# A change to a kernel

A Trainium2 kernel in raw Bass. Each change is traced through the code before it is run; then its result is given, and at the end why.

## The inputs

From the reference program:

~~~python
kernel_name = 'mk_metaformer_d1_conv_nchw128_570e5f'
~~~

The reference program's inputs, by name, type and shape:

~~~text
x: float32 [32, 128, 110, 110]
L0_conv_conv_w: float32 [1, 128, 7, 7]
L0_conv_conv_b: float32 [1]
L0_conv_bn_g: float32 [1]
L0_conv_bn_b: float32 [1]
L0_conv_bn_m: float32 [1]
L0_conv_bn_v: float32 [1]
L0_conv_w_qkv: float32 [384, 128]
L0_conv_b_qkv: float32 [384]
L0_conv_w_o: float32 [128, 128]
L0_conv_b_o: float32 [128]
L0_conv_ln1_g: float32 [128]
L0_conv_ln1_b: float32 [128]
L0_conv_w1: float32 [256, 128]
L0_conv_b1: float32 [256]
L0_conv_w2: float32 [128, 256]
L0_conv_b2: float32 [128]
L0_conv_ln2_g: float32 [128]
L0_conv_ln2_b: float32 [128]
L0_ffn_gate_w: float32 [64, 128]
L0_ffn_gate_b: float32 [64]
L0_ffn_weight1: float32 [64, 129, 512]
L0_ffn_weight2: float32 [64, 513, 128]
~~~

## The kernel

This version passes the check below. Parts that the changes do not touch are left out, as marked.

~~~python
import numpy as np
import concourse.bass as bass
from concourse import mybir
from contextlib import ExitStack
F32 = mybir.dt.float32
BF16 = mybir.dt.bfloat16
U32 = mybir.dt.uint32
ALU = mybir.AluOpType
ACT = mybir.ActivationFunctionType
AX = mybir.AxisListType
C = 128
H = 110
NPIX = H * H
NLOADS = 25
TAPS, DIL, PAD = 7, 5, 15
NTAP = TAPS * TAPS
KTOK = 768
NCH = KTOK // 128
HALF = KTOK // 2
# ... lines 20 to 26 left out
ROWS = NPIX + KTOK
NEG = -1.0e30
FAR = 3.0e7
GROUPS = -(-H // 4)
XRING = 5
# ... lines 32 to 38 stand in the diff
C_IOTA = C_SH + H + 2 * PAD
C_HROW = C_IOTA + 128
C_W = C_HROW + H
C_TH = C_W + 1
C_S1 = C_TH + 8
C_RAMP = C_S1 + 1
NCONST = C_RAMP + 7
# ... lines 46 to 68 left out
        self.eng, self.it, self.products = eng, it, {}
# ... lines 70 to 74 left out
class Own:
    def __init__(self, eng, sem, k, per, before=0):
        self.eng, self.sem, self.per, self.before, self.n = eng, sem, per, before, 0
        self.times = k.times if isinstance(k, Round) else lambda per: k * per
    def step(self, ins):
        ins.then_inc(self.sem, 1)
        self.n += 1
    def wait(self):
        self.eng.wait_ge(self.sem, self.times(self.per) + (self.before + self.n))
    def link(self, ins):
        self.step(ins)
        self.wait()
    def pad(self):
        assert self.n < self.per, self.n
        self.eng.sem_inc(self.sem, self.per - self.n)
def bc(ap, shape, at):
    return ap.unsqueeze(at).broadcast_to(shape)
# ... lines 92 to 100 left out
def hold(eng, sem):
    eng.sem_inc(sem, 1)
def token_phase(nc, B, io, scr, outer):
    ctx = ExitStack()
    with ctx:
        def sb(name, shape, dt=F32):
            return ctx.enter_context(nc.sbuf_tensor(name, shape, dt))
        sem = outer["sem"]
        K = outer["K"]
        lists = outer["lists"]
        ident = K[:, C_ID:C_ID + 128]
        onesH = K[0:H, C_ONE:C_ONE + H]
        table = scr["table"]
        glog = scr["glog"]
        current = scr["current"]
# ... lines 116 to 127 left out
        identb = sb("identb", [128, 128], BF16)
        XR = [sb(f"XR{i}", [C, 4 * H]) for i in range(XRING)]
# ... lines 130 to 137 stand in the diff
            sb(n, [128, 6]) for n in ("rowf", "curf", "pix", "stok", "qtok", "sd", "rs", "bh")]
        pixi, rowi, curi = [sb(n, [128, 6], U32) for n in ("pixi", "rowi", "curi")]
# ... lines 140 to 145 left out
        eqx = sb("eqx", [H, H + 1])
        need = sb("need", [H, 1])
# ... lines 148 to 158 stand in the diff
        bs = sb("bs", [128, 6, 6])
        mx, mr = [sb(n, [128, 48]) for n in ("mx", "mr")]
# ... lines 161 to 177 left out
        QP, KP = [pmem[:, 768 + 1152 * i:1920 + 1152 * i].bitcast(BF16).rearrange("p (a n) -> p a n", a=3)
                  for i in range(2)]
# ... lines 180 to 185 stand in the diff
            return ps[:, :, 0:HALF].rearrange("p a (t c) -> p a t c", c=C)
        def six(t):
# ... lines 188 to 193 left out
        x_in = [sem(f"x_in{i}") for i in range(XRING)]
        x_per = [16 * len(range(i, GROUPS, XRING)) for i in range(XRING)]
        y_stored = [sem(f"y_stored{b}") for b in range(5)]
# ... lines 197 to 202 left out
        S = {n: sem(n) for n in names}
        max_in = [sem(f"max_in{i}") for i in range(2)]
        def at(k, per, n):
            return k[0].times(per) + (k[1] * per + n)
        def number(k):
            return k[0].it + k[1]
        def rounds(eng, one):
# ... lines 210 to 217 left out
            for n in range(B, B + 3):
                it = Round(eng, n)
                one(it, *images(n, it))
        def tap_rows(i):
            d = DIL * i - PAD
# ... lines 223 to 237 stand in the diff
            loads = [(K[:, :], io["const"]), (WG[:, 0:NTAP], io["conv_w"]), (WG[:, NTAP:MAPS], io["gateT"]), (Wqkv[:, :], io["wqkvT"]),
                     (Wo[:, :], io["woT"]), (W1[:, :], io["w1T"]),
# ... lines 240 to 256 left out
            def load(k, g):
                before = g - XRING if g >= XRING else GROUPS - 1 - (GROUPS - 1 - g) % XRING - GROUPS
                sp.wait_ge(S["rows_ready"], at(k, GROUPS, GROUPS + before + 1))
                m = min(4, H - 4 * g)
                sp.dma_start(XR[g % XRING][:, 0:m * H],
                             io["x"][bass.ds(number(k), 1), :, 4 * g * H:(4 * g + m) * H].rearrange("a c n -> (a c) n")
                             ).then_inc(x_in[g % XRING], 16)
            def copy_rows(k, one_back):
                if one_back is not None:
                    sp.wait_ge(S["table_stored"], at(one_back, 16, 16))
                    hold(sp, outer["sp_held"])
                for b in range(5):
                    sp.wait_ge(y_stored[b], at(k, 16, 16))
                    hold(sp, outer["sp_held"])
# ... lines 271 to 281 stand in the diff
                sp.dma_start(glog[bass.ds(number(k) // 2, 1), b * BR * H:(b + 1) * BR * H, bass.ds(number(k) & 1, 1), :
                                  ].rearrange("o (h w) a e -> w (o h a) e", w=H),
                             PG[:, b * BR:(b + 1) * BR, NTAP:MAPS]).then_inc(S["g_stored"], 16)
            def one(it, kn, kd, kl, ka, kp):
                if kn is not None:
                    for g in range(XRING):
                        load(kn, g)
# ... lines 289 to 304 stand in the diff
                    sp.wait_ge(S["x1_ready"], at(ka, 1, 1))
                    hold(sp, outer["sp_held"])
                    sp.dma_start(table[bass.ds(ka[0].times(ROWS) + (ka[1] * ROWS + NPIX), KTOK), :].rearrange("(t p) c -> p t c", p=128),
# ... lines 308 to 313 left out
            for b in range(5):
                sp.wait_ge(y_stored[b], B * 16)
# ... lines 316 to 320 left out
        def _(pool):
            def one(it, kn, kd, kl, ka, kp):
# ... lines 323 to 337 left out
                if kd is not None:
                    pool.wait_ge(S["row_stats"], at(kd, 4, 4))
                    for b in range(5):
                        rows = slice(b * BR, (b + 1) * BR)
                        nc.gpsimd.tensor_tensor(PG[:, rows, NTAP:MAPS], PG[:, rows, NTAP:MAPS],
                                                bc(gsc[:, rows], [H, BR, E], 2), ALU.mult).then_inc(S["g_scaled"], 1)
                if kl is not None:
                    for b in range(5):
                        pool.wait_ge(y_stored[b], at(kl, 16, 16))
                    pool.wait_ge(S["rows_known"], at(kl, 1, 1))
# ... lines 348 to 379 left out
        def _(act):
# ... lines 381 to 384 left out
            def one(it, kn, kd, kl, ka, kp):
                own = Own(act, act_own, it, ACT_PER)
                def dense(g):
                    n = min(4, H - 4 * g)
                    act.wait_ge(S["rows_ready"], at(kn, GROUPS, GROUPS + g + 1))
                    if kd is not None and (g == 0 or (4 * g + n - 1) // BR > (4 * g - 1) // BR):
                        act.wait_ge(y_stored[(4 * g + n - 1) // BR], at(kd, 16, 16))
                    a_.activation(XT[:, 4 * g:4 * g + n, :], PD[g % 2][0:H, 0:n * C].rearrange("p (a c) -> p a c", a=n),
                                  ACT.Copy).then_inc(S["xt_copied"], 1)
                    a_.activation(PG[:, 4 * g:4 * g + n, :], PO[g % 2][0:H, 0:n * MAPS].rearrange("p (a m) -> p a m", a=n),
                                  ACT.Copy).then_inc(S["pg_copied"], 1)
                def turned(n):
# ... lines 397 to 399 left out
                    a_.activation(TT[:, :, :], halves(PS[1]), ACT.Copy).then_inc(S["tt_ready"], 1)
                def root(n):
                    act.wait_ge(S["u_var"], at(ka, 3, n))
                    a_.activation(sd[:, :], mv[:, :, 1], ACT.Sqrt, bias=eps[:, 1:2]).then_inc(S["sd3"], 1)
                def spread_rows(first, last):
                    for h in range(first, last):
                        ins = a_.activation(XT[:, h, :], XT[:, h, :], ACT.Identity, bias=Bn[:, h:h + 1], scale=A1[:, h:h + 1])
                        if h % BR == BR - 1:
                            ins.then_inc(S["y_rows"], 1)
# ... lines 409 to 414 left out
                def heads_out(g):
# ... lines 416 to 420 left out
                    a_.activation(OE[g % 2], PD[g % 2][:, 0:HALF], ACT.Copy).then_inc(S["o_copied"], 1)
                if kd is not None:
                    act.wait_ge(S["row_stats"], at(kd, 4, 1))
                    a_.activation(t1[:, :], var[:, :], ACT.Sqrt, bias=eps[0:H, 0:1]).then_inc(S["row_roots"], 1)
                    act.wait_ge(S["conv_ready"], at(kd, 1, 1))
                    own.link(a_.activation(t0[:, :], PO[0][0:H, 0:H], ACT.Gelu, bias=bna[0:H, 2:3], scale=bna[0:H, 1:2]))
                    if kl is not None:
                        act.wait_ge(S["mask_ready"], at(kl, 2, 1))
                    a_.activation(imp[:, :], t0[:, :], ACT.Exp, scale=-1.0).then_inc(S["row_roots"], 1)
                    act.wait_ge(S["row_stats"], at(kd, 4, 3))
                    a_.activation(t0[:, :], gsc[:, :], ACT.Sqrt, bias=eps[0:H, 1:2]).then_inc(S["row_roots"], 1)
                    spread_rows(0, ROWS_IN_MAX // 3)
                if ka is not None:
# ... lines 434 to 436 left out
                for n in range(48):
# ... lines 438 to 441 left out
                    if ka is not None:
# ... lines 443 to 447 left out
                        a_.activation(PR[n % 4][:, :, :], halves(PS[n % 2]), ACT.Exp).then_inc(S["exp_done"], 1)
# ... lines 449 to 452 left out
                if kn is not None and kd is not None:
                    act.wait_ge(S["g_stored"], at(kd, 80, 80))
# ... lines 455 to 460 stand in the diff
                        act.wait_ge(S["tq_ps"], at(kl, 1, 1))
                        if ka is not None:
                            act.wait_ge(S["wo_ps"], at(ka, 1, 1))
                        a_.activation(TT[:, :, :], halves(PS[1]), ACT.Copy).then_inc(S["tq_ready"], 1)
                    if ka is not None and g == WO_AT + 3:
                        root(1)
                    if kl is not None and g == QK_AT + 1:
                        act.wait_ge(S["qk_ps"], at(kl, 2, 1))
                        a_.activation(F[0].rearrange("p (a n) -> p a n", a=2), halves(PS[0]), ACT.Identity, bias=bna[:, 3:4],
                                      scale=0.25).then_inc(S["qk_copied"], 1)
                        act.wait_ge(S["qk_ps"], at(kl, 2, 2))
                        a_.activation(F[1].rearrange("p (a n) -> p a n", a=2), halves(PS[1]), ACT.Identity, bias=bcol[:, 1:2]
                                      ).then_inc(S["qk_copied"], 1)
                    if ka is not None and g == TURN3_AT + 1:
                        turned(2)
                    if ka is not None and g == H_AT + 1:
                        for b in range(2):
                            act.wait_ge(S["h_ps"], at(ka, 2, b + 1))
                            a_.activation(HT[b][:, :, :], halves(PS[b]), ACT.Relu, bias=bcol[:, 2 + b:3 + b]
                                          ).then_inc(S["h_ready"], 1)
# ... lines 481 to 499 left out
        def _(dve):
            v = nc.vector
            once = Own(dve, dve_own, 0, 0)
# ... lines 503 to 505 left out
            once.step(v.memset(negt[:, :], NEG))
            once.step(v.memset(gbase[:, :], 0.0))
            once.step(v.memset(gstep[:, :], 1.0))
            once.step(v.memset(cbase[:, :], 0.0))
            once.step(v.memset(V[:, :, :, :], 0.0))
# ... lines 511 to 516 stand in the diff
            once.link(v.scalar_tensor_tensor(WGc[:, :], PO[0][:, 0:MAPS], -1.0 / C, WG[:, :], ALU.mult, ALU.add))
            dve.wait_ge(bn_root, 1)
            once.link(v.reciprocal(bna[:, 1:2], bna[:, 0:1]))
            once.link(v.tensor_tensor(bna[:, 1:2], bna[:, 1:2], bnp[:, 1:2], ALU.mult))
            once.link(v.tensor_tensor(bna[:, 2:3], bnp[:, 0:1], bnp[:, 3:4], ALU.subtract))
# ... lines 522 to 526 left out
            dve.sem_inc(S["setup_done"], 1)
            def one(it, kn, kd, kl, ka, kp):
                own = Own(dve, dve_own, it, DVE_PER, before=DVE_PER)
                link, step = own.link, own.step
                def dense(g):
                    n = min(4, H - 4 * g)
                    dve.wait_ge(S["xt_copied"], at(kn, GROUPS, g + 1))
                    for h in range(4 * g, 4 * g + n):
                        step(v.bn_stats(ST[:, h, :], XT[:, h, :]))
                def stats(src):
                    for c in range(NCH):
                        step(v.bn_stats(bs[:, c, :], src[:, c, :]))
# ... lines 539 to 546 stand in the diff
                def variance():
                    own.wait()
                    step(v.tensor_tensor(mean[:, :], ST[:, :, 1], ST[:, :, 4], ALU.add))
                    step(v.tensor_tensor(t0[:, :], ST[:, :, 1], ST[:, :, 4], ALU.subtract))
                    link(v.tensor_tensor(var[:, :], ST[:, :, 2], ST[:, :, 5], ALU.add))
# ... lines 552 to 555 left out
                    v.tensor_tensor(var[:, :], var[:, :], t0[:, :], ALU.add).then_inc(S["row_stats"], 1)
                def root_inverse():
                    dve.wait_ge(S["row_roots"], at(kd, 3, 1))
                    dve.wait_ge(S["pg_copied"], at(kd, GROUPS, GROUPS))
                    v.reciprocal(r[:, :], t1[:, :]).then_inc(S["row_stats"], 1)
                def importance():
# ... lines 562 to 569 left out
                    v.tensor_tensor(gsc[:, :], t1[:, :], var[:, :], ALU.mult).then_inc(S["row_stats"], 1)
                def gate_factor():
                    dve.wait_ge(S["row_roots"], at(kd, 3, 3))
                    link(v.reciprocal(t1[:, :], t0[:, :]))
                    v.tensor_tensor(gsc[:, :], A1[:, :], t1[:, :], ALU.mult).then_inc(S["row_stats"], 1)
# ... lines 575 to 583 left out
                def narrow(i):
# ... lines 585 to 590 left out
                    if i == SEARCH - 1:
                        dve.sem_inc(S["thr_ready"], 1)
                def masks():
                    step(v.tensor_scalar(eqx[:, 0:H], imp[:, :], thr[:, 0:1], None, ALU.is_equal))
                    link(v.tensor_scalar(gt[:, :], imp[:, :], thr[:, 0:1], None, ALU.is_gt))
                    v.tensor_reduce(eqx[:, H:H + 1], gt[:, :], AX.X, ALU.add).then_inc(S["mask_ready"], 1)
                def scale_parts():
                    link(v.tensor_copy(sp3[:, 0, :], s[:, :]))
                    link(v.tensor_tensor(u1, s[:, :], sp3[:, 0, :], ALU.subtract))
# ... lines 600 to 635 stand in the diff
                    link(v.tensor_copy(lst[:, :], PO[0][:, 0:30]))
                    step(v.tensor_tensor(stok[:, :], lst[:, 12:18], lst[:, 18:24], ALU.add))
                    link(v.scalar_tensor_tensor(pix[:, :], lst[:, 6:12], float(H), lst[:, 0:6], ALU.mult, ALU.add))
# ... lines 639 to 651 left out
                    v.tensor_scalar(gstep[:, :], gstep[:, :], -1.0, 2.0 * ROWS, ALU.mult, ALU.add).then_inc(S["rows_known"], 1)
                def max_parts(half):
# ... lines 654 to 659 left out
                    v.tensor_tensor(m3[:, 2, cols], mr[:, cols], m3[:, 1, cols], ALU.subtract).then_inc(S["max_parts"], 1)
# ... lines 661 to 676 left out
                def split(n, parts):
                    dve.wait_ge(S["qk_copied"], at(kl, 2, n + 1))
# ... lines 679 to 682 left out
                def values():
                    dve.wait_ge(S["v_ps"], at(kl, 1, 1))
                    v.tensor_copy(V[:, :, :, 0:HD].rearrange("p (a t) h d -> p a t h d", a=2),
                                  thirds(PS[0]).rearrange("p a t (h d) -> p a t h d", d=HD)).then_inc(S["v_ready"], 1)
                def heads_out(g):
# ... lines 688 to 690 left out
                    if g:
                        dve.wait_ge(S["o_ready"], at(ka, 4, g))
                    link(v.reciprocal(rd[:, :, :], pv[:, :, :, HD]))
                    v.tensor_tensor(U[:, 3 * half:3 * half + 3, 64 * hg:64 * hg + 64].rearrange("p t (j d) -> p t j d", d=HD),
                                    pv[:, :, :, 0:HD], bc(rd[:, :, :], [128, 3, 4, HD], 3), ALU.mult
                                    ).then_inc(S["o_ready"], 1)
                def residual(ready):
# ... lines 698 to 700 left out
                    dve.sem_inc(S["u_var"], 1)
                def norm(gi, n):
                    dve.wait_ge(S["sd3"], at(ka, 3, n))
                    link(v.reciprocal(rs[:, :], sd[:, :]))
                    for c in range(NCH):
                        step(v.tensor_scalar(U[:, c, :], U[:, c, :], mv[:, c, 0:1], rs[:, c:c + 1], ALU.subtract, ALU.mult))
                    own.wait()
                    if gi is not None:
                        link(v.tensor_tensor(U[:, :, :], U[:, :, :], bc(brow[:, gi, :], [128, NCH, C], 1), ALU.mult))
# ... lines 710 to 723 stand in the diff
                        gate_factor()
                    if ka is not None:
                        dve.wait_ge(S["max_ps"], at(ka, 48, n + 1))
                        v.tensor_reduce(mx[:, n:n + 1], halves(PS[n % 2]), AX.XY, ALU.max).then_inc(S["max_read"], 1)
                        if n == HALF_AT:
# ... lines 729 to 734 left out
                for i in range(SEARCH):
# ... lines 736 to 739 left out
                    if kl is not None:
                        if i == 0:
# ... lines 742 to 750 stand in the diff
                if ka is not None:
                    heads_out(2)
                    heads_out(3)
# ... lines 754 to 759 stand in the diff
                    if ka is not None and g == WO_AT + 4:
                        norm(0, 1)
# ... lines 762 to 770 stand in the diff
                    if ka is not None and g == W2_AT + 4:
                        norm(2, 2)
                        link(v.tensor_tensor(U[:, :, :], U[:, :, :], bc(brow[:, 3, :], [128, NCH, C], 1), ALU.add))
# ... lines 774 to 776 left out
                        dve.sem_inc(S["u_var"], 1)
                    if ka is not None and g == W2_AT + 7:
                        norm(None, 3)
                        dve.sem_inc(S["u_ready"], 1)
# ... lines 781 to 787 left out
        def _(pe):
            t = nc.tensor
            pe.sem_inc(S["rows_ready"], GROUPS)
            pe.wait_ge(wloaded, NLOADS * 16)
            t.matmul(PO[0][:, 0:MAPS], K[:, C_ONE:C_ONE + 128], WG[:, :], start=True, stop=True).then_inc(wsummed, 1)
            pe.wait_ge(S["setup_done"], 1)
            def one(it, kn, kd, kl, ka, kp):
                def dense(g):
                    pe.wait_ge(x_in[g % XRING], at(kn, x_per[g % XRING], 16 * (g // XRING + 1)))
                    if g >= 2:
                        pe.wait_ge(S["xt_copied"], at(kn, GROUPS, g - 1))
                        pe.wait_ge(S["pg_copied"], at(kn, GROUPS, g - 1))
                    for j in range(min(4, H - 4 * g)):
                        xs = XR[g % XRING][:, j * H:(j + 1) * H]
                        t.transpose(PD[g % 2][0:H, j * C:(j + 1) * C], xs, ident)
                        ins = t.matmul(PO[g % 2][0:H, j * MAPS:(j + 1) * MAPS], xs, WGc[:, :], start=True, stop=True)
                    ins.then_inc(S["rows_ready"], 1)
                def conv(first, last):
                    for n in range(first, min(last, NTAP)):
# ... lines 807 to 810 left out
                        ins = t.matmul(PO[0][0:H, lo:hi], K[0:H, C_SH + DIL * j:C_SH + DIL * j + H],
                                       PG[:, lo + d:hi + d, i * TAPS + j], start=(n == 0), stop=(n == NTAP - 1))
                        if n == NTAP - 1:
                            ins.then_inc(S["conv_ready"], 1)
                def totals(i):
                    m = 7 if i < SEARCH - 1 else 1
# ... lines 817 to 825 stand in the diff
                        pe.wait_ge(S["aoh_ready"], at(kl, NA, b + 1))
                        if b == 0:
                            pe.wait_ge(S["ranks_ready"], at(kl, 1, 1))
                            if kd is not None:
# ... lines 830 to 836 stand in the diff
                        ins = t.transpose(ps[:, c // 3, (c % 3) * 128:(c % 3) * 128 + 128], src[:, c, :], ident)
                    ins.then_inc(inc, 1)
# ... lines 839 to 858 left out
                def weigh(m):
                    g, kc = m // 6, m % 6
                    pe.wait_ge(S["exp_done"], at(ka, 48, 2 * m + 2))
                    if kc == 0 and g >= 2:
                        pe.wait_ge(S["o_ready"], at(ka, 4, g - 1))
# ... lines 864 to 867 left out
                def turn_heads(g):
                    pe.wait_ge(S["o_copied"], at(ka, 4, g + 1))
# ... lines 870 to 878 stand in the diff
                        pe.wait_ge(S["sel_lg_ready"], at(kp, 1, 1))
                        pe.wait_ge(S["tt_ready"], at(kp, 3, 3))
                    pe.wait_ge(S["v_ready"], at(ka, 1, 1))
                    pe.wait_ge(S["qk_copied"], at(ka, 2, 2))
                for n in range(48):
                    if ka is not None:
                        h, q = n // 6, n % 6
                        if n >= 2:
                            pe.wait_ge(S["max_read"], at(ka, 48, n - 1))
                        for a in range(2):
                            ins = t.matmul(PS[n % 2][:, a, 0:HALF], QS[0:KROWS, h, q * 128:(q + 1) * 128],
                                           KS[0:KROWS, h, a * HALF:(a + 1) * HALF], start=True, stop=True)
# ... lines 891 to 900 stand in the diff
                    pe.wait_ge(max_in[0], at(ka, 48, 48))
                for n in range(48):
# ... lines 903 to 909 stand in the diff
                    g, kc = m // 6, m % 6
                    if n < 2:
# ... lines 912 to 923 left out
                    if n % 2 and m >= 1:
                        weigh(m - 1)
                        if m % 6 == 2 and m >= 8:
# ... lines 927 to 938 stand in the diff
                        turn(U, PS[1], S["tt_ps"])
                        add_bias(PS[0], 1)
                    if ka is not None and g == WO_AT:
# ... lines 942 to 946 left out
                    if kl is not None and g == QK_AT:
                        pe.wait_ge(S["tq_ready"], at(kl, 1, 1))
                        if ka is not None:
                            pe.wait_ge(S["u_var"], at(ka, 3, 1))
                        project(PS[0], Wqkv[:, 0:C], S["qk_ps"])
                        project(PS[1], Wqkv[:, C:2 * C], S["qk_ps"])
                    if kl is not None and g == V_AT:
                        pe.wait_ge(S["qk_copied"], at(kl, 2, 1))
                        add_bias(PS[0], 0)
                        project_rows(PS[0], Wqkv[:, 2 * C:3 * C], S["v_ps"])
                    if ka is not None and g == TURN3_AT:
                        pe.wait_ge(S["u_ready"], at(ka, 2, 1))
                        if kl is not None:
                            pe.wait_ge(S["qk_copied"], at(kl, 2, 2))
                        turn(TK, PS[1], S["tt_ps"])
                    if ka is not None and g == H_AT:
                        pe.wait_ge(S["tt_ready"], at(ka, 3, 2))
                        if kl is not None:
                            pe.wait_ge(S["v_ready"], at(kl, 1, 1))
                        project(PS[0], W1[:, 0:C], S["h_ps"])
                        project(PS[1], W1[:, C:2 * C], S["h_ps"])
                    if ka is not None and g == W2_AT:
                        pe.wait_ge(S["h_ready"], at(ka, 2, 2))
# ... lines 970 to 976 left out
                    if ka is not None and g == TURN4_AT:
                        pe.wait_ge(S["u_ready"], at(ka, 2, 2))
                        turn(U, PS[1], S["tt_ps"])
                    if ka is not None and g == LG_AT:
                        pe.wait_ge(S["tt_ready"], at(ka, 3, 3))
                        for c in range(NCH):
                            ins = t.matmul(PS[0][:, 0, c * E:(c + 1) * E], TT[:, c // 3, (c % 3) * 128:(c % 3) * 128 + 128],
                                           WG[:, NTAP:MAPS], start=True, stop=True)
                        ins.then_inc(S["sel_lg_ps"], 1)
                    if kn is not None:
                        dense(g)
            rounds(pe, one)
def pick_phase(nc, B, io, scr, outer):
    ctx = ExitStack()
    with ctx:
        def sb(name, shape, dt=F32):
            return ctx.enter_context(nc.sbuf_tensor(name, shape, dt))
# ... lines 994 to 996 left out
        K, topv, rows, PT, gb = outer["K"], outer["topv"], outer["rows"], outer["PT"], outer["gb"]
# ... lines 998 to 1015 left out
        S = {n: sem("pick_" + n) for n in """turned l_filled max_ready exp_done idx_ready var_ready sd_ready
            scale_ready scaled summed""".split()}
        at = lambda k, per, n: k * per + n
        PER = 60
# ... lines 1020 to 1057 left out
        def _(act):
            a_ = nc.scalar
            act.sem_inc(S["l_filled"], len(pt))
# ... lines 1061 to 1103 left out
        def _(dve):
            v = nc.vector
            once = Own(dve, own_sem, 0, PER)
# ... lines 1107 to 1114 left out
            def places(own, i, u):
                link, step = own.link, own.step
                link(v.max_index(mi[:, :], mval[u][:, :], L[u][:, :]))
                link(v.tensor_copy(rf[:, :], mi[:, :]))
                link(v.tensor_scalar(rf[:, :], rf[:, :], pbase[:, 0:1], None, ALU.add))
                step(v.tensor_scalar(pbase[:, :], pbase[:, :], 2.0 * ROWS, None, ALU.add))
                step(v.tensor_copy(rows[:, bass.ds(i * TOPE, TOPE)], rf[:, :]))
                v.tensor_copy(ri[u][:, :], rf[:, :]).then_inc(S["idx_ready"], 1)
            def moments(own, j, u):
# ... lines 1124 to 1134 left out
                dve.sem_inc(S["var_ready"], 1)
# ... lines 1136 to 1162 left out
        def _(pe):
            t_ = nc.tensor
            pe.sem_inc(S["turned"], GRING)
# ... lines 1166 to 1193 left out
def expert_phase(nc, B, io, scr, outer):
    ctx = ExitStack()
    with ctx:
        def sb(name, shape, dt=F32):
            return ctx.enter_context(nc.sbuf_tensor(name, shape, dt))
        sem = outer["sem"]
        K, PT = outer["K"], outer["PT"]
# ... lines 1201 to 1215 left out
        S = {n: sem("ex_" + n) for n in "b1_in b2_in b1_turned b1_ready picked h_ps h_biased h_ready o_ps o_ready stored0 stored1".split()}
# ... lines 1217 to 1228 left out
        def _(pool):
            pool.dma_start(B2[:, :, :], io["weight2"][:, HID, :].rearrange("(g j) c -> j g c", j=4)).then_inc(S["b2_in"], 16)
            for g in range(NG):
                pool.wait_ge(S["o_ready"], g + 1)
# ... lines 1233 to 1238 left out
        def _(dve):
            v = nc.vector
            v.tensor_copy(four[:, :, :], bc(K[0:4, C_ID:C_ID + 4], [4, 4, 32], 2)).then_inc(S["picked"], 1)
# ... lines 1242 to 1246 left out
            def biased(g):
                dve.wait_ge(S["h_ps"], g + 1)
                if g >= 2:
                    dve.wait_ge(S["h_ready"], g - 1)
# ... lines 1251 to 1254 left out
            def result(g):
# ... lines 1256 to 1258 left out
                v.tensor_copy(OS[g % 2][:, :], psO[g % 2][:, 0:C]).then_inc(S["o_ready"], 1)
# ... lines 1260 to 1265 left out
        def _(act):
            act.dma_start(B1[:, :], io["weight1"][:, C, :]).then_inc(S["b1_in"], 16)
            for g in range(NG):
# ... lines 1269 to 1271 left out
                nc.scalar.activation(HG[g % 2][:, :, :, :], HB[g % 2][:, :, :, :], ACT.Gelu).then_inc(S["h_ready"], 1)
        @block.tensor
        def _(pe):
# ... lines 1275 to 1291 left out
            def output(g):
                pe.wait_ge(w2_in[g % NW], 64 * (g // NW + 1))
                pe.wait_ge(S["h_ready"], g + 1)
                if g >= 2:
                    pe.wait_ge(S["o_ready"], g - 1)
# ... lines 1297 to 1309 left out
def finish_phase(nc, B, io, scr, outer):
    ctx = ExitStack()
    with ctx:
        def sb(name, shape, dt=F32):
            return ctx.enter_context(nc.sbuf_tensor(name, shape, dt))
        sem = outer["sem"]
        K, topv, rows, lists = outer["K"], outer["topv"], outer["rows"], outer["lists"]
# ... lines 1317 to 1329 left out
        S = {n: sem("sc_" + n) for n in """loaded diag_ready spread_ps eq_ready sums_ps rows_ready scattered
            tokens_in tokens_out tokens_done turned copied0 copied1 copied2""".split()}
        at = lambda k, per, n: k * per + n
        PER = 60
# ... lines 1334 to 1349 left out
        OPERANDS_AT, EQ_AT, EL_AT, SUM_AT, ADD_AT = 6, 7, 11, 12, 20
# ... lines 1351 to 1370 left out
        def _(pool):
            pool.sem_inc(S["tokens_done"], 1)
# ... lines 1373 to 1377 left out
            def one(i, more):
# ... lines 1379 to 1397 left out
                pool.sem_inc(S["tokens_done"], 1)
# ... lines 1399 to 1403 left out
        def _(act):
            for r in range(RING):
                act.sem_inc(f_out[r], 16)
            for part in (0, 2):
                act.sem_inc(S[f"copied{part}"], 1)
# ... lines 1409 to 1427 left out
        def _(dve):
            v = nc.vector
            dve.sem_inc(S["copied1"], 1)
# ... lines 1431 to 1445 left out
            def earlier(own):
# ... lines 1447 to 1450 left out
                dve.sem_inc(S["eq_ready"], 1)
            def add(own, k):
# ... lines 1453 to 1461 left out
                dve.sem_inc(S["rows_ready"], 1)
# ... lines 1463 to 1489 left out
        def _(pe):
            t = nc.tensor
            pe.sem_inc(S["turned"], NP * TWO)
# ... lines 1493 to 1533 left out
def build(nc, B, io, scr):
    with ExitStack() as ctx:
        outer = {
            "sem": lambda name: ctx.enter_context(nc.semaphore(name)),
            "K": ctx.enter_context(nc.sbuf_tensor("K", [128, NCONST], F32)),
            "lists": ctx.enter_context(nc.sbuf_tensor("lists", [128, B * NCH], U32)),
            "gb": ctx.enter_context(nc.sbuf_tensor("gb", [128, 1], F32)),
            "psum2": [ctx.enter_context(nc.psum_tensor(f"pair{i}", [128, 2, 512], F32)) for i in range(2)],
            "psum": [ctx.enter_context(nc.psum_tensor(f"bank{i}", [128, 512], F32)) for i in range(4)],
# ... lines 1543 to 1549 left out
        for name in ("topv", "rows"):
            outer[name] = ctx.enter_context(nc.sbuf_tensor(name, [128, B // 2 * TOPE], F32))
        outer["PT"] = ctx.enter_context(nc.sbuf_tensor("PT", [C, B * E], F32))
# ... lines 1553 to 1555 left out
def kernel(**inputs):
# ... lines 1557 to 1577 left out
    scr = {
        "parts": nc.dram_tensor("parts", (2, C, 3, KTOK), BF16, kind="Internal").ap(),
        "current": nc.dram_tensor("current", (2 * NPIX, C), F32, kind="Internal").ap(),
        "table": nc.dram_tensor("table", (B * ROWS, C), F32, kind="Internal").ap(),
        "glog": nc.dram_tensor("glog", (B // 2, ROWS, 2, E), F32, kind="Internal").ap(),
        "picked": nc.dram_tensor("picked", (B // 2 * 128, TOPE * C), F32, kind="Internal").ap(),
        "expert_out": nc.dram_tensor("expert_out", (B, E, C), F32, kind="Internal").ap(),
# ... lines 1585 to 1588 left out
~~~

## The check

Each version is built for the chip and then run in the instruction-level simulator with its race detector on. The run must end, and the outputs must be finite and agree with the reference within bounds. A version can fail by a data race, a semaphore race, a deadlock, NaN or inf, wrong values, a read of memory that it has not written, or a refusal by the build. The simulator fills memory that was never written with NaN and refuses most reads of bytes that still belong to an earlier tile. The race detector takes semaphore waits and drains, with what follows from them, as order. Queue order serves between TensorE's matmuls and transposes, except in the row-tile case below; on another engine it does not order a compute instruction's write after an earlier compute instruction's read, whatever the distance. It also counts as data races, when nothing orders them, two engines on one PSUM bank and 32-partition quadrant, reads included; two matmuls from different row tiles of one tiling mode into one bank and quadrant; and two Pool instructions in which different Q7 cores both read or both write the same 16 partitions, the cores being counted from each operand's start partition. A wait on an engine's compute instruction covers its earlier compute instructions. Most reads of SBUF or PSUM bytes last written under another tensor's name are refused, padding included.

## Change 1, to the kernel above

~~~diff
--- before.py
+++ after.py
@@ -32,7 +32,7 @@
 SEARCH = 9
 GRING = 13
 BR = 22
-AR = 11
+AR = 10
 NA = H // AR
 DVE_PER, ACT_PER = 800, 20
 C_ID, C_ONE, C_LT, C_SH = 0, 128, 256, 384
@@ -130,8 +130,10 @@
         XT = sb("XT", [H, H, C])
         PG = sb("PG", [H, H, MAPS])
         ST = sb("ST", [H, H, 6])
-        mean, var, r, imp, s, t0, t1, A1, Bn, gsc, gt, sel, ar = [
-            sb(n, [H, H]) for n in ("mean", "var", "r", "imp", "s", "t0", "t1", "A1", "Bn", "gsc", "gt", "sel", "ar")]
+        imp, s, t0, t1, A1, Bn, gsc, gt, sel, ar = [
+            sb(n, [H, H]) for n in ("imp", "s", "t0", "t1", "A1", "Bn", "gsc", "gt", "sel", "ar")]
+        moments = sb("moments", [H, 3, H])
+        mean, var, r = [moments[:, i, :] for i in range(3)]
         negt = sb("negt", [128, E])
         gbase, gstep, cbase, base = [sb(n, [128, 1]) for n in ("gbase", "gstep", "cbase", "base")]
         rowf, curf, pix, stok, qtok, sd, rs, bh = [
@@ -148,11 +150,14 @@
         sp3 = sb("sp3", [H, 3, H], BF16)
         u0, u1 = [cmpb[:, 2 * i:2 * i + 2, :].rearrange("p a h -> p (a h)").bitcast(F32) for i in range(2)]
         RHf = PG[:, :, 0:15].bitcast(BF16)
-        RH = RHf.rearrange("p h (j b) -> p h j b", b=6)
-        steps = PG[:, :, 16:20].bitcast(BF16).rearrange("p h m -> p m h")
-        bone = PG[:, :, 20:23].bitcast(BF16)
+        RH = RHf.rearrange("p h (j b) -> p j b h", b=6)
+        spare = ST[:, :, :].rearrange("p h s -> p (h s)")
+        steps = spare[:, 0:7 * H // 2].bitcast(BF16).rearrange("p (m h) -> p m h", m=7)
+        arb = spare[:, 7 * H // 2:4 * H].bitcast(BF16)
+        bone = moments[:, :, :].rearrange("p a h -> p (a h)").bitcast(BF16).rearrange("p (b h) -> p b h", b=6)
+        iota = sb("iota", [H, 128, 2], BF16)
         amem = sb("amem", [128, 1536])
-        aoh = [amem[0:H, 768 * i:768 * i + 64 * AR].bitcast(BF16).rearrange("p (a n) -> p a n", a=AR) for i in range(2)]
+        aoh = [amem[0:H, 768 * i:768 * i + 64 * AR].bitcast(BF16).rearrange("p (n a) -> p n a", a=AR) for i in range(2)]
         HT = [amem[:, 768 * i:768 * (i + 1)].rearrange("p (a n) -> p a n", a=2) for i in range(2)]
         lst = sb("lst", [128, 30])
         mv = sb("mv", [128, 6, 2])
@@ -180,6 +185,7 @@
         PD = [outer["psum"][i] for i in range(2)]
         PS = [outer["psum2"][i] for i in range(2)]
         PO = [outer["psum"][2 + i] for i in range(2)]
+        ranked = [PS[0][0:H, i, HALF:HALF + H + 1] for i in range(2)]
         def halves(ps):
             return ps[:, :, 0:HALF]
         def thirds(ps):
@@ -223,15 +229,21 @@
             return d, max(0, -d), min(H, H - d)
         TAP_ORDER = [3, 0, 1, 2, 4, 5, 6]
         TAP_LIST = [(i, j) for i in TAP_ORDER for j in range(TAPS)]
-        MASK_AT, ROOT_AT, EQ_AT, CHOOSE_AT, SEL_AT, RANK_AT, CONV_AT, SPLIT_AT = 3, 1, 5, 14, 17, 20, 5, 22
-        IMP_AT, HALF_AT, FACTOR_AT, TURN_MAX_AT = 26, 28, 31, 2
+        ROOT_AT, CONV_AT, IMP_AT, HALF_AT, FACTOR_AT, TURN_MAX_AT = 1, 4, 26, 28, 31, 2
+        MASK_AT, EQ_AT, CHOOSE_AT, SEL_AT, RANK_AT = 5, 9, 11, 15, 18
         TAPS_IN_SLOT = 3
         ROWS_IN_MAX = 40
         SEARCH_AT = {3 + 5 * i: i for i in range(SEARCH)}
-        LIST_AT = {16 + 5 * i: 2 * i for i in range(NA // 2)}
+        LIST_AT = {17: (0, 3), 22: (3, 6), 27: (6, 9), 32: (9, NA)}
         ROWS_IN_EXP = 28
         REST = ROWS_IN_MAX + ROWS_IN_EXP
-        TURN1_AT, WO_AT, TURN2_AT, QK_AT, V_AT, TURN3_AT, H_AT, W2_AT, TURN4_AT, LG_AT = 0, 1, 3, 4, 6, 7, 9, 11, 19, 21
+        TURN1_AT, WO_AT, TURN2_AT, QK_AT, V_AT, TURN3_AT, H_AT, W2_AT, TURN4_AT, LG_AT = 1, 2, 4, 5, 7, 8, 10, 12, 20, 22
+        STORE_AT = {1: 2, 8: 3, 15: 4}
+        def store_rows(eng, held, k, b):
+            eng.wait_ge(S["y_rows"], at(k, 5, b + 1))
+            hold(eng, outer[held])
+            eng.dma_start(current[bass.ds((number(k) & 1) * NPIX + b * BR * H, BR * H), :].rearrange(
+                "(h w) c -> w h c", w=H), XT[:, b * BR:(b + 1) * BR, :]).then_inc(y_stored[b], 16)
         block = ctx.enter_context(nc.Block())
         @block.sync
         def _(sp):
@@ -271,11 +283,6 @@
                 sp.dma_start(table[bass.ds(k[0].times(ROWS) + k[1] * ROWS, NPIX), :].rearrange("(a n) c -> a (n c)", n=10),
                              current[bass.ds((number(k) & 1) * NPIX, NPIX), :].rearrange("(a n) c -> a (n c)", n=10)
                              ).then_inc(S["table_stored"], 16)
-            def store_rows(k, b):
-                sp.wait_ge(S["y_rows"], at(k, 5, b + 1))
-                hold(sp, outer["sp_held"])
-                sp.dma_start(current[bass.ds((number(k) & 1) * NPIX + b * BR * H, BR * H), :].rearrange(
-                    "(h w) c -> w h c", w=H), XT[:, b * BR:(b + 1) * BR, :]).then_inc(y_stored[b], 16)
             def store_gate(k, b):
                 sp.wait_ge(S["g_scaled"], at(k, 5, b + 1))
                 hold(sp, outer["sp_held"])
@@ -289,16 +296,11 @@
                 if kl is not None:
                     copy_rows(kl, ka)
                 if kd is not None:
-                    store_rows(kd, 0)
+                    store_rows(sp, "sp_held", kd, 0)
                     for b in range(5):
                         store_gate(kd, b)
-                    store_rows(kd, 1)
-                    store_rows(kd, 2)
+                    store_rows(sp, "sp_held", kd, 1)
                 for g in range(XRING, GROUPS):
-                    if kd is not None and g == XRING + 8:
-                        store_rows(kd, 3)
-                    if kd is not None and g == XRING + 15:
-                        store_rows(kd, 4)
                     if kn is not None:
                         load(kn, g)
                 if ka is not None:
@@ -455,6 +457,8 @@
                 if kn is not None and kl is not None:
                     act.wait_ge(S["aoh_used"], at(kl, NA, NA))
                 for g in range(GROUPS):
+                    if kd is not None and g in STORE_AT:
+                        store_rows(act, "act_held", kd, STORE_AT[g])
                     if ka is not None and g == TURN1_AT:
                         turned(1)
                     if kl is not None and g == TURN2_AT:
@@ -511,6 +515,7 @@
             once.step(v.memset(KS[KROWS:KROWS + 3, :, :], 1.0))
             dve.wait_ge(wloaded, NLOADS * 16)
             once.link(v.tensor_copy(identb[:, :], ident))
+            once.step(v.tensor_copy(iota[:, :, :], bc(K[0:H, C_IOTA:C_IOTA + 128], [H, 128, 2], 2)))
             once.link(v.memset(V[:, :, :, HD:HD + 1], 1.0))
             dve.sem_inc(pool_ready, 1)
             dve.wait_ge(wsummed, 1)
@@ -539,8 +544,8 @@
                     own.wait()
                     combine(v, own, mv, bs, bh)
                 def rank(a, b):
-                    step(v.tensor_copy(a, PD[0][0:H, 0:H]))
-                    link(v.tensor_copy(b, PD[1][0:H, 0:H]))
+                    step(v.tensor_copy(a, ranked[0][:, 0:H]))
+                    link(v.tensor_copy(b, ranked[1][:, 0:H]))
                     link(v.tensor_tensor_scan(ar[:, :], K[0:H, C_ONE:C_ONE + H], a, 0.0, ALU.mult, ALU.add))
                     link(v.tensor_tensor(ar[:, :], ar[:, :], a, ALU.subtract))
                     link(v.tensor_tensor(ar[:, :], ar[:, :], b, ALU.add))
@@ -600,36 +605,37 @@
                     link(v.tensor_copy(sp3[:, 1, :], u1))
                     link(v.tensor_tensor(sp3[:, 2, :], u1, sp3[:, 1, :], ALU.subtract))
                 def choose():
-                    dve.wait_ge(S["mask_ranked"], at(kl, 2, 1))
-                    step(v.tensor_scalar(need[:, :], PD[0][0:H, H:H + 1], -1.0, float(KTOK), ALU.mult, ALU.add))
+                    dve.wait_ge(S["mask_ranked"], at(kd, 2, 1))
+                    step(v.tensor_scalar(need[:, :], ranked[0][:, H:H + 1], -1.0, float(KTOK), ALU.mult, ALU.add))
                     rank(u0, u1)
                     link(v.tensor_scalar(ar[:, :], ar[:, :], need[:, :], None, ALU.is_lt))
                     link(v.tensor_tensor(ar[:, :], ar[:, :], eqx[:, 0:H], ALU.mult))
                     v.tensor_tensor(sel[:, :], ar[:, :], gt[:, :], ALU.add).then_inc(S["mask_ready"], 1)
                 def places():
-                    dve.wait_ge(S["mask_ranked"], at(kl, 2, 2))
+                    dve.wait_ge(S["mask_ranked"], at(kd, 2, 2))
                     rank(u0, u1)
                     link(v.tensor_scalar(u0, sel[:, :], -4096.0, 4096.0, ALU.mult, ALU.add))
                     link(v.tensor_tensor(ar[:, :], ar[:, :], u0, ALU.add))
                 def list_steps():
                     link(v.tensor_tensor(steps[:, 0:7, :], bc(ar[:, :], [H, 7, H], 1),
                                          bc(K[0:H, C_RAMP:C_RAMP + 7], [H, 7, H], 2), ALU.is_ge))
-                    step(v.tensor_tensor(bone.rearrange("p h b -> p b h"), steps[:, 0:6, :], steps[:, 1:7, :], ALU.subtract))
+                    step(v.tensor_tensor(bone[:, :, :], steps[:, 0:6, :], steps[:, 1:7, :], ALU.subtract))
                     link(v.tensor_reduce(t0[:, :], steps[:, 1:6, :].rearrange("p m h -> p h m"), AX.X, ALU.add))
-                    link(v.scalar_tensor_tensor(ar[:, :], t0[:, :], -128.0, ar[:, :], ALU.mult, ALU.add))
+                    link(v.scalar_tensor_tensor(arb[:, :], t0[:, :], -128.0, ar[:, :], ALU.mult, ALU.add))
                 def list_values():
-                    step(v.tensor_scalar(RH[:, :, 0, :], bone, K[0:H, C_W:C_W + 1], None, ALU.mult))
-                    step(v.tensor_tensor(RH[:, :, 1, :], bone, bc(K[0:H, C_HROW:C_HROW + H], [H, H, 6], 2), ALU.mult))
+                    step(v.tensor_scalar(RH[:, 0, :, :], bone[:, :, :], K[0:H, C_W:C_W + 1], None, ALU.mult))
+                    step(v.tensor_tensor(RH[:, 1, :, :], bone[:, :, :], bc(K[0:H, C_HROW:C_HROW + H], [H, 6, H], 1), ALU.mult))
                     for j in range(3):
-                        step(v.tensor_tensor(RH[:, :, 2 + j, :], bone, bc(sp3[:, j, :], [H, H, 6], 2), ALU.mult))
+                        step(v.tensor_tensor(RH[:, 2 + j, :, :], bone[:, :, :], bc(sp3[:, j, :], [H, 6, H], 1), ALU.mult))
                     own.wait()
                     dve.sem_inc(S["ranks_ready"], 1)
                 def one_hots(first, last):
                     for b in range(first, last):
                         if b >= 2:
                             dve.wait_ge(S["aoh_used"], at(kl, NA, b - 1))
-                        v.tensor_tensor(aoh[b % 2], bc(K[0:H, C_IOTA:C_IOTA + 128], [H, AR, 128], 1),
-                                        bc(ar[:, b * AR:(b + 1) * AR], [H, AR, 128], 2), ALU.is_equal
+                        v.tensor_tensor(aoh[b % 2].rearrange("p n (q a) -> p n q a", a=2), bc(iota[:, :, :], [H, 128, AR // 2, 2], 2),
+                                        bc(arb[:, b * AR:(b + 1) * AR].rearrange("p (q a) -> p q a", a=2), [H, 128, AR // 2, 2], 1),
+                                        ALU.is_equal
                                         ).then_inc(S["aoh_ready"], 1)
                 def read_list():
                     dve.wait_ge(S["aoh_used"], at(kl, NA, NA))
@@ -710,14 +716,6 @@
                 for n in range(48):
                     if kd is not None and n == ROOT_AT:
                         root_inverse()
-                    if kl is not None and n == MASK_AT:
-                        masks()
-                    if kl is not None and n == SPLIT_AT:
-                        scale_parts()
-                    if kl is not None and n == CHOOSE_AT:
-                        choose()
-                    if kl is not None and n == RANK_AT:
-                        places()
                     if kd is not None and n == IMP_AT:
                         importance()
                     if kd is not None and n == FACTOR_AT:
@@ -742,9 +740,9 @@
                             list_steps()
                         if i == 1:
                             list_values()
-                        if 2 <= i < 2 + NA // 2:
-                            one_hots(2 * (i - 2), 2 * (i - 2) + 2)
-                        if i == 2 + NA // 2:
+                        if 2 <= i < 6:
+                            one_hots(3 * (i - 2), min(3 * (i - 2) + 3, NA))
+                        if i == 6:
                             read_list()
                     if kd is not None:
                         narrow(i)
@@ -754,6 +752,13 @@
                 for g in range(GROUPS):
                     if kl is not None and g == 0:
                         tokens()
+                    if kd is not None and g == MASK_AT:
+                        masks()
+                    if kd is not None and g == CHOOSE_AT:
+                        choose()
+                    if kd is not None and g == RANK_AT:
+                        places()
+                        scale_parts()
                     if ka is not None and g == WO_AT + 1:
                         dve.wait_ge(S["carried"], at(ka, 2, 2))
                         residual("wo_ps")
@@ -762,9 +767,9 @@
                         v.tensor_tensor(TK[:, :, :], U[:, :, :], bc(brow[:, 1, :], [128, NCH, C], 1), ALU.add
                                         ).then_inc(S["u_ready"], 1)
                     if kl is not None and g == V_AT + 1:
+                        values()
                         split(0, QP)
                         split(1, KP)
-                        values()
                     if ka is not None and g == W2_AT + 2:
                         dve.wait_ge(S["u_ready"], at(ka, 2, 1))
                         residual("ff_ps")
@@ -817,9 +822,9 @@
                     pe.wait_ge(S["cnt_ready"], at(kd, SEARCH, i + 1))
                     t.matmul(PO[1][0:H, 0:m], onesH, cnt[:, 0:m], start=True, stop=True).then_inc(S["totals_ready"], 1)
                 def ranks(which, mask, n):
-                    pe.wait_ge(S["mask_ready"], at(kl, 2, which))
-                    t.matmul(PD[0][0:H, 0:n], onesH, mask[:, 0:n], start=True, stop=True)
-                    t.matmul(PD[1][0:H, 0:H], K[0:H, C_LT:C_LT + H], mask[:, 0:H], start=True, stop=True
+                    pe.wait_ge(S["mask_ready"], at(kd, 2, which))
+                    t.matmul(ranked[0][:, 0:n], onesH, mask[:, 0:n], start=True, stop=True)
+                    t.matmul(ranked[1][:, 0:H], K[0:H, C_LT:C_LT + H], mask[:, 0:H], start=True, stop=True
                              ).then_inc(S["mask_ranked"], 1)
                 def the_list(first, last):
                     for b in range(first, last):
@@ -830,7 +835,7 @@
                                 pe.wait_ge(S["row_roots"], at(kd, 3, 2))
                         for i in range(AR):
                             h = b * AR + i
-                            ins = t.matmul(PO[0][:, 0:30], aoh[b % 2][:, i, :], RHf[:, h, :], start=(h == 0), stop=(h == H - 1))
+                            ins = t.matmul(PO[0][:, 0:30], aoh[b % 2][:, :, i], RHf[:, h, :], start=(h == 0), stop=(h == H - 1))
                         ins.then_inc(S["aoh_used"], 1)
                 def turn(src, ps, inc):
                     for c in range(NCH):
@@ -870,9 +875,6 @@
                     for c in range(3):
                         ins = t.transpose(PD[g % 2][:, c * 128:(c + 1) * 128], OE[g % 2][:, c * 128:(c + 1) * 128], ident)
                     ins.then_inc(S["oT_ps"], 1)
-                if kd is not None:
-                    pe.wait_ge(S["xt_copied"], at(kd, GROUPS, GROUPS))
-                    pe.wait_ge(S["pg_copied"], at(kd, GROUPS, GROUPS))
                 if ka is not None:
                     pe.wait_ge(S["heads_in"], at(ka, 2 * SLOTS * 16, 2 * SLOTS * 16))
                     if kp is not None:
@@ -891,10 +893,8 @@
                         ins.then_inc(S["max_ps"], 1)
                         if n == HALF_AT + 2:
                             turn_max(0)
-                    if kl is not None and n == EQ_AT:
-                        ranks(1, eqx, H + 1)
-                    if kl is not None and n == SEL_AT:
-                        ranks(2, sel, H)
+                    if kd is not None and n == CONV_AT:
+                        pe.wait_ge(S["pg_copied"], at(kd, GROUPS, GROUPS))
                     if kd is not None and n >= CONV_AT:
                         conv(TAPS_IN_SLOT * (n - CONV_AT), TAPS_IN_SLOT * (n - CONV_AT) + TAPS_IN_SLOT)
                 if ka is not None:
@@ -903,7 +903,7 @@
                     if kd is not None and n in SEARCH_AT:
                         totals(SEARCH_AT[n])
                     if kl is not None and n in LIST_AT:
-                        the_list(LIST_AT[n], LIST_AT[n] + 2)
+                        the_list(*LIST_AT[n])
                     if ka is None:
                         continue
                     m = n // 2
@@ -927,12 +927,21 @@
                             turn_heads(m // 6 - 1)
                 if ka is not None:
                     weigh(23)
+                if kn is not None:
+                    if kd is not None:
+                        pe.wait_ge(S["thr_ready"], at(kd, 1, 1))
+                    if kl is not None:
+                        pe.wait_ge(S["rows_known"], at(kl, 1, 1))
+                    if ka is not None:
+                        pe.wait_ge(S["o_ready"], at(ka, 4, 3))
+                    dense(0)
+                if ka is not None:
                     turn_heads(3)
-                if kn is not None and kd is not None:
-                    pe.wait_ge(S["thr_ready"], at(kd, 1, 1))
-                if kn is not None and kl is not None:
-                    pe.wait_ge(S["rows_known"], at(kl, 1, 1))
-                for g in range(GROUPS):
+                for g in range(1, GROUPS):
+                    if kd is not None and g == EQ_AT:
+                        ranks(1, eqx, H + 1)
+                    if kd is not None and g == SEL_AT:
+                        ranks(2, sel, H)
                     if ka is not None and g == TURN1_AT:
                         pe.wait_ge(S["o_ready"], at(ka, 4, 4))
                         pe.wait_ge(S["exp_done"], at(ka, 48, 48))
~~~

### Trace

1. Hunks in order.
- AR 11→10, so NA = 110/10 = 11 (it was 10).
- mean, var, r become slices of `moments` [H,3,H].
- RH is re-viewed. steps and arb go onto ST, bone onto `moments`. iota is new in bf16. aoh goes to (n a).
- `ranked` = PS[0][0:H, i, 384:495].
- The slot constants and LIST_AT change. `store_rows` becomes shared.
- SP loses blocks 2, 3, 4. ACT issues them at g = 1, 8, 15.
- DVE writes iota in setup. rank/choose/places read `ranked` and count by kd.
- list_steps, list_values and one_hots are re-laid out.
- masks/choose/places/scale_parts move from the 48-loops into the GROUPS loop. values() goes before the splits.
- PE ranks write `ranked` under kd. The xt_copied wait is gone. pg_copied moves to n = 4. ranks go to g = 9 and 15. dense(0) is pulled before turn_heads(3).

2. Sizes. steps: 7*110/2 = 385 words, 770 bf16. arb: words 385..440, 110 bf16. ST has 660 words per partition, so both fit without overlap. bone: 330 words = 660 bf16 = 6*110. aoh: 64*10 = 640 words of 768. ranked ends at column 495 ≤ 512, inside one bank for each i.

3. Does reuse of ST and `moments` clash? DVE reads ST in variance() for kd, and list_steps writes it at i = 0 of the later search loop. dense(g) rewrites ST only in the GROUPS loop, after the one_hots at i = 2..5. mean/var/r are used up to importance() at n = 26 and in printed gate code at n = 31, before i = 0. The printed uses are disjoint in time. The omitted ones (552-555, 562-569, 575-583) are not guessed at.

4. Are the bf16 values exact? iota is 0..127. arb is ar minus 128·t0: selected tokens give 0..127, exact. Unselected ones start at 4096 and lose at most 640, so they stay far above 127 even rounded. No false match.

5. List schedule. DVE i = 2,3,4,5 gives b = 0-2, 3-5, 6-8, 9-10. PE lists at n = 17, 22, 27, 32. At i = 2, b = 2 waits aoh_used ≥ 1, which PE gives at n = 17. PE's totals(2) at n = 13 needs cnt count 3. At i = 3, b = 5 waits for 4, given at n = 22, before totals(4) at n = 23. At i = 5, b = 10 waits for 9, given at n = 32. No cycle, and 11 blocks match NA.

6. Image counts. mask_ready and mask_ranked get two increments per image, now under kd. The ACT wait `at(kl, 2, 1)` is met by the preceding round's increment. Counts agree.

7. Stores on ACT. Block 3 is issued at g = 8 and waits for y_rows 4, that is row 87, which ACT itself spreads. REST = 68, so rows 68..87 must be spread in groups before g = 8. Those lines are omitted (481-499), as is the creation of `outer["act_held"]`. Nothing printed shows a fault. dense overwrites row 66 at g = 16, and block 4 from g = 22, after both stores, with y_stored waited on.

8. Removed wait: xt_copied(kd, GROUPS, GROUPS) on PE. Later weigh waits exp_done, an ACT increment after all of ACT's XT copies. pg_copied at n = 4 precedes the first conv. That closes in steady rounds.

9. dense(0) before turn_heads(3): it waits thr_ready, rows_known and o_ready 3. turn_heads(3) writes PD[1], dense(0) PD[0]. dense(1) follows TURN1's wait for o_ready 4. No loop appears.

10. Now `ranked` in PS[0]. Who else is on those two banks around g = 9? PE at g = 7 runs `project_rows(PS[0], ..., S["v_ps"])`. DVE at g = V_AT+1 = 8 runs values(), reading `thirds(PS[0])`, both banks, columns 0:384, all partitions, then increments v_ready. PE at g = 9 runs `ranks(1, eqx, H + 1)`: matmuls into PS[0] banks 0 and 1, partitions 0..109. Its one wait is `mask_ready, at(kd, 2, 1)`, which DVE raises in masks() at g = MASK_AT = 5, three groups before values().

11. Does another PE wait order values() first? `pe.wait_ge(S["v_ready"], at(kl, 1, 1))` stands at H_AT = 10, after ranks. At g = 8 the turn waits u_ready 1 (raised in DVE's work before its g = 8) and qk_copied, an ACT count. dense(7) and dense(8) wait x_in, xt_copied and pg_copied, which are DMA and ACT counts. In the GROUPS loop, ACT's printed waits on DVE up to there are on u_var, from g = 5. DVE never holds ACT for v_ready in printed lines. So the PE write is unordered after the DVE read. Columns differ, but the Trainium skill's PSUM page says the guard must be by bank × quadrant, not address, and quadrants 0..3 are shared.

12. Next pair. DVE choose() at g = 11 reads ranked[0] and ranked[1] after mask_ranked 1. PE, having issued ranks at g = 9, goes on to `project(PS[0], W1...)` at g = 10, waiting tt_ready and v_ready only. v_ready is from DVE g = 8, before choose(). So the PE write and the DVE read meet on the same banks with nothing between. ACT at g = H_AT+1 = 11 reads `halves(PS[0])` after h_ps 1, with no wait on choose(): an ACT read against a DVE read of one bank, also counted. The old code kept ranks in PD, in the 48-loop, away from these PS users.

13. Could round shape avoid it? kd with kl and ka all present is the steady round, and kd with kl comes in the fill. Both pairs occur. ranks(2) at g = 15 against residual("ff_ps") at g = 14 has the same form, but its bank is in omitted lines.

14. Values. The ranks' start=True clears bits in banks whose V group is already complete, and later projections restart, so sums are not harmed. Layout and numeric changes close. Steps 11 and 12 leave PSUM bank accesses by PE, DVE and ACT unordered on PS[0]. The forecast is a data race, first met in a round that has kd with kl around g = 9 to 11.

Verdict before the run: it fails with a data race (chance of passing: 14 in 100).

### Result

The version failed with a data race.

~~~text
PsumBankConflict: PSUM bank conflict (core 0): DVE READ(pair0) and the earlier PE WRITE(pair0) both use PSUM bank 0, partitions 0-31, and nothing orders them: the earlier instruction is PE instruction #762 and engine DVE is only synchronized with PE instructions through #753.
Prior Instruction I-9875 :  PE Matmult wait:S[mask_ready]>=3 out=[dt.float32@pair0_set+384:[[1024, 110], [1, 111]]] in=[dt.float32@eqx_set:[[111, 110], [1, 111]], dt.float32@K_set+128:[[779, 110], [1, 110]]] start_tensor_calc=True stop_tensor_calc=True tile_size=(128, 128) tile_position=(0, 0) 
Current Instruction I-5128 : DVE TensorCopy wait:S[v_ps]>=1 out=[dt.float32@V_set:[[1536, 128], [32, 48], [1, 16]]] in=[dt.float32@pair0_set:[[1024, 128], [512, 2], [1, 384]]]  update:S[v_ready]++1
~~~

## Trying a fix

Steps 10 to 12 found this fault. The earlier access is PE instruction #762, `ranks(1, eqx, H + 1)` on `pair0` column 384, waiting only for `mask_ready`. The current one is the DVE copy in `values()`, and DVE is synchronized with PE only through #753. Later `ranked` reads need guards too.

~~~diff
--- before.py
+++ after.py
@@ -231,5 +231,5 @@
         TAP_LIST = [(i, j) for i in TAP_ORDER for j in range(TAPS)]
         ROOT_AT, CONV_AT, IMP_AT, HALF_AT, FACTOR_AT, TURN_MAX_AT = 1, 4, 26, 28, 31, 2
-        MASK_AT, EQ_AT, CHOOSE_AT, SEL_AT, RANK_AT = 5, 9, 11, 15, 18
+        MASK_AT, EQ_AT, CHOOSE_AT, SEL_AT, RANK_AT = 5, 9, 9, 15, 18
         TAPS_IN_SLOT = 3
         ROWS_IN_MAX = 40
@@ -878,4 +878,6 @@
                 if ka is not None:
                     pe.wait_ge(S["heads_in"], at(ka, 2 * SLOTS * 16, 2 * SLOTS * 16))
+                    if kd is not None:
+                        pe.wait_ge(S["row_stats"], at(kd, 4, 1))
                     if kp is not None:
                         pe.wait_ge(S["sel_lg_ready"], at(kp, 1, 1))
@@ -940,6 +942,10 @@
                 for g in range(1, GROUPS):
                     if kd is not None and g == EQ_AT:
+                        if kl is not None:
+                            pe.wait_ge(S["v_ready"], at(kl, 1, 1))
                         ranks(1, eqx, H + 1)
                     if kd is not None and g == SEL_AT:
+                        if ka is not None:
+                            pe.wait_ge(S["u_var"], at(ka, 3, 2))
                         ranks(2, sel, H)
                     if ka is not None and g == TURN1_AT:
@@ -970,4 +976,6 @@
                         turn(TK, PS[1], S["tt_ps"])
                     if ka is not None and g == H_AT:
+                        if kd is not None:
+                            pe.wait_ge(S["mask_ready"], at(kd, 2, 2))
                         pe.wait_ge(S["tt_ready"], at(ka, 3, 2))
                         if kl is not None:
~~~

`v_ready` puts `values()` before the first ranks, `mask_ready` puts `choose()` before the H projections, `u_var` puts the second residual before the second ranks, and `row_stats` puts `places()` before the next round's first score matmul. `CHOOSE_AT` 9 precedes that PE wait, so no cycle should form. The risk is left-out code: likely `variance()` runs before the 48-loop and `u_var` 2 follows the residual. A hidden fault elsewhere in this large change weighs most. Chance of passing: 71 in 100.

The patched version passed the check.

The run confirms that the patched version meets no reported race and no deadlock; it was not run on a chip. The patch cures the fault and keeps `ranked` in PS[0]. It gives up overlap: PE waits at `H_AT` for `choose()`, and before the first score matmul for `row_stats`, also in rounds where u_ready 2 already orders `places()`. The place of `variance()` was guessed, since its call is left out. That u_var 2 follows the second residual was no guess: `residual()` ends with the printed `dve.sem_inc(S["u_var"], 1)`, and only the lines before it are left out. No run tested each added wait, or `CHOOSE_AT` 9, alone.

## Why change 1 failed

The Trainium skill's PSUM page asks for a guard by bank and 32-partition quadrant, not by address, so spare columns of PS[0] give no protection. Before the change the rank sums stood in PD, inside the 48-loop, away from the users of PS[0].

A chip would be exposed too: it does not arbitrate, and an overlap raises `PSUM_COLLISION` with mostly wrong reads. Whether the accesses overlap in time is not run.

The trace in hindsight. Steps 10 and 11 decided it: the pair and its columns are those in the message, and the missing v_ready wait is one that the patched version adds.

Two steps hold a false statement. Step 3 says that mean, var or r is used in the printed gate code at n = 31, but `gate_factor()` reads only t0, t1 and A1. The last printed use is var in `importance()` at n = 26, so the times stay disjoint in the printed lines. Step 5 says "b = 10 waits for 9, given at n = 32". Count 9 comes from block 8, in `(6, 9)` at n = 27. The no-cycle result stands.

Step 12's pairs need ka and are not named by the message. The patched version orders both: PE waits for mask_ready 2 before the W1 projection, and ACT's `halves(PS[0])` read follows that projection through h_ps. Step 13's ff_ps doubt rested on left-out lines, and the patched version adds a u_var wait there.

The trace did not follow the read in `places()` into the next round, where the first score matmul writes PS[0]. In the fill, where the round before has no ka, no printed wait orders the two; the patched version adds the row_stats wait.

Steps 3 and 7 left ST reuse and `act_held` to omitted lines; the patched version keeps both and passes.

To carry over. When a small result moves into spare columns of a PSUM bank that another pipeline stage uses, list every reader and writer of that bank by quadrant, across the round boundary too. Check that the new write is ordered after the other engines' earlier accesses, and that other engines' next accesses, reads included, are ordered after the new result's write and its reader.
